# A change to a kernel

A Trainium2 kernel in raw Bass. Each change is traced through the code before it is run; then its result is given, and at the end why.

## The inputs

From the reference program:

~~~python
kernel_name = 'mk_adj_ffn_d1_adj_r2_10da6a'
_drawn_inputs = setup_inputs
def setup_inputs(seed: int=0):
    np.random.seed(seed)
    _w = jnp.asarray
    def _rec_inputs():
        import jax
        import jax.numpy as jnp
        _gk = jax.random.key(seed)
        x = -0.0002928 + 1 * jax.random.normal(jax.random.fold_in(_gk, 1), (128, 64, 128), jnp.float32)
        _a = jax.random.bernoulli(jax.random.fold_in(_gk, 2), 0.125, (64, 64))
        _a = jnp.logical_or(_a, jnp.swapaxes(_a, -1, -2))
        _a = jnp.logical_or(_a, jnp.eye(64, dtype=bool))
        adj = _a.astype(jnp.int32)
        return (x, adj)
    x, adj = _rec_inputs()
    def _L0_gnn_setup():
        import jax, jax.numpy as jnp
        import numpy as np
        ALPHA = 0.2
        key = jax.random.key(seed)
        k1, k2, k3, k4 = jax.random.split(key, 4)
        B, N, Din, Dout = (8, 1024, 128, 128)
        h = jax.random.normal(k1, (B, N, Din), dtype=jnp.float32)
        adj = jax.random.randint(k2, (N, N), 0, 2, dtype=jnp.int32)
        w_bound = float(np.sqrt(6.0 / (Din + Dout)))
        a_bound = float(np.sqrt(6.0 / (2 * Dout + 1)))
        W = jax.random.uniform(k3, (Din, Dout), dtype=jnp.float32, minval=-w_bound, maxval=w_bound)
        a = jax.random.uniform(k4, (2 * Dout, 1), dtype=jnp.float32, minval=-a_bound, maxval=a_bound)
        return {'h': h, 'adj': adj, 'W': W, 'a': a}
    _L0_gnn_all = _L0_gnn_setup()
    _L0_gnn_in = {k: v for k, v in _L0_gnn_all.items() if k in ('W', 'a')}
    del _L0_gnn_all
    def _L0_ffn_setup():
        import jax, jax.numpy as jnp
        import numpy as np
        B, S, D, H, E, K = (8, 4096, 128, 512, 8, 2)
        key = jax.random.key(seed)
        ks = jax.random.split(key, 7)
        s_in = 1.0 / np.sqrt(D)
        s_hid = 1.0 / np.sqrt(H)
        return {'x': jax.random.normal(ks[0], (B, S, D), dtype=jnp.float32), 'Wg': jax.random.uniform(ks[1], (E, D), jnp.float32, -s_in, s_in), 'bg': jax.random.uniform(ks[2], (E,), jnp.float32, -s_in, s_in), 'W1': jax.random.uniform(ks[3], (E, H, D), jnp.float32, -s_in, s_in), 'b1': jax.random.uniform(ks[4], (E, H), jnp.float32, -s_in, s_in), 'W2': jax.random.uniform(ks[5], (E, D, H), jnp.float32, -s_hid, s_hid), 'b2': jax.random.uniform(ks[6], (E, D), jnp.float32, -s_hid, s_hid)}
    _L0_ffn_all = _L0_ffn_setup()
    _L0_ffn_in = {k: v for k, v in _L0_ffn_all.items() if k in ('Wg', 'bg', 'W1', 'b1', 'W2', 'b2')}
    del _L0_ffn_all
    return {'x': x, 'adj': adj, 'L0_gnn_W': _L0_gnn_in['W'], 'L0_gnn_a': _L0_gnn_in['a'], 'L0_ffn_Wg': _L0_ffn_in['Wg'], 'L0_ffn_bg': _L0_ffn_in['bg'], 'L0_ffn_W1': _L0_ffn_in['W1'], 'L0_ffn_b1': _L0_ffn_in['b1'], 'L0_ffn_W2': _L0_ffn_in['W2'], 'L0_ffn_b2': _L0_ffn_in['b2']}
def setup_inputs(seed=0):
    import zlib
    import numpy as np
    out = dict(_drawn_inputs(seed))
    spreads = {}
    factors = {'L0_ffn_b1': 4.006, 'L0_ffn_b2': 3.186}
    for name, (base, spread) in spreads.items():
        noise = np.random.default_rng([zlib.crc32(name.encode()), seed]).standard_normal(out[name].shape)
        drawn = base * np.exp(spread * noise) if base else spread * noise
        out[name] = jnp.asarray(drawn.astype(out[name].dtype))
    for name, factor in factors.items():
        out[name] = (out[name] * factor).astype(out[name].dtype)
    return out
~~~

## The kernel

This version passes the check below. Parts that the changes do not touch are left out, as marked.

~~~python
import concourse.bass as bass
from concourse import mybir
from contextlib import ExitStack
F32 = mybir.dt.float32
F32R = mybir.dt.float32r
BF16 = mybir.dt.bfloat16
I32 = mybir.dt.int32
U32 = mybir.dt.uint32
ALU = mybir.AluOpType
ACT = mybir.ActivationFunctionType
AX = mybir.AxisListType.X
P = 128
NODES = 64
TOKENS = 128 * NODES
D = 128
H = 512
E = 8
SUB = 4
GROUP = SUB * P
GROUPS = TOKENS // GROUP
HC = H // P
WEIGHT, ID = D, D + 1
ROW = D + 2
CAP = TOKENS + GROUP
EPS = 1e-5
SLOPE = 0.2
AHEAD = 4
BATCHES = [slice(0, 1), slice(1, AHEAD)]
BATCH = AHEAD - 1
FULL = TOKENS // GROUP
BUFS = 4
QUADS = 7
POOL_SUMS = 4
PE_SUMS = 7
PE_FIRST = 4
WARM_START, WARM_FIRST = 10, 8
FILL_STEP, FILL_NORM = 3, 8
SURE = 4
SURE_BLOCKS = 2 * SURE
SURE_GROUPS = 11
MOST_BLOCKS = TOKENS * 2 // GROUP + 2 * E
STAGES = 5
MASKED = -1e30
META = 4
LEAD = 2
FIRST = 1
HIGH, LOW = 14, 15
C_IDENT = 0
C_BEFORE = C_IDENT + P
C_EXPERT = C_BEFORE + P
C_BASE = C_EXPERT + 2 * SUB * E
C_TOKEN = C_BASE + SUB * E
C_PAD = C_TOKEN + 2 * SUB
C_FULL = C_PAD + SUB
C_END = C_FULL + FULL
def shape_constants(np):
# ... lines 57 to 59 left out
    c[:, C_EXPERT:C_BASE] = np.tile(np.arange(E), 2 * SUB)
    c[:, C_BASE:C_TOKEN] = np.tile(np.arange(E) * CAP, SUB)
# ... lines 62 to 67 left out
def gnn_moe_kernel(nc, x, adj, w, wt, a, wg_t, bg, w1_t, b1_t, w2_t, b2_t, consts, out):
    ctx = ExitStack()
    with ctx:
        def sb(name, shape, dt=F32):
            return ctx.enter_context(nc.sbuf_tensor(name, shape, dt))
        def sem(name):
            return ctx.enter_context(nc.semaphore(name))
        slots = nc.dram_tensor("expert_slots", [E * CAP + LEAD * GROUP, ROW], F32, kind="Internal").ap()
        moe_rows = nc.dram_tensor("moe_rows", [2 * TOKENS + 2 * GROUP, D], F32, kind="Internal").ap()
# ... lines 77 to 98 left out
        bg_sb = sb("bg_sb", [P, E])
        b1_sb = sb("b1_sb", [P, E, HC])
        b2_sb = sb("b2_sb", [P, E])
        w1_raw = sb("w1_raw", [P, E, H])
        w2_raw = sb("w2_raw", [P, E, HC, D])
        w1_hi = sb("w1_hi", [P, E, H], F32R)
        w1_lo = sb("w1_lo", [P, E, H], F32R)
# ... lines 106 to 179 left out
        def moe_in(k, g):
            free = E if k == 0 else E - 1
            home = ((w1_raw, w2_raw), (w1_hi, w1_lo, w2_hi))[k][g // free][:, g % free]
            return home.bitcast(F32) if len(home.shape) == 2 else home.bitcast(F32).rearrange("p c d -> p (c d)")
        bank = [ctx.enter_context(nc.psum_tensor(f"bank{n}", [P, 512], F32)) for n in range(8)]
# ... lines 185 to 196 left out
        c_bg = sem("c_bg")
        c_b1 = sem("c_b1")
        c_b2 = sem("c_b2")
        c_w1 = sem("c_w1")
        c_w2 = sem("c_w2")
        int_zeros = sem("int_zeros")
        row_zeros = sem("row_zeros")
# ... lines 204 to 267 left out
        met = sem("met")
# ... lines 269 to 295 left out
        yt_ps = sem("yt_ps")
        ys_ok = sem("ys_ok")
        stood = sem("stood")
        sum_ok = sem("sum_ok")
        pe_sum_ok = sem("pe_sum_ok")
        final_ok = sem("final_ok")
        out_ok = sem("out_ok")
        due_met = sem("due_met")
        moe_got, moe_got1 = ([sem(f"{n}{g}") for g in range(GROUPS)] for n in ("moe_got", "moe_got1_"))
        x_in, rows_out = ([sem(f"{n}{q}") for q in range(2)] for n in ("x_in", "rows_out"))
        scattered = [sem(f"scattered{b}") for b in range(BUFS)]
        def tiles(ap):
            return ap[:, :].rearrange("p (t j) -> p t j", t=SUB)
        def later(n):
            return not isinstance(n, int) or n > 0
        def norms(gx):
            return 2 if not isinstance(gx, int) or gx + AHEAD < GROUPS else 1
        pe_groups = range(PE_FIRST, PE_FIRST + PE_SUMS)
        sum_banks = [bank[n] for n in range(8) if n != 5]
        def by_steps(eng, step, end=GROUPS + STAGES - 1):
            def at(t):
                step(t, [t - n if 0 <= t - n < GROUPS else None for n in range(STAGES)], t % 2, t // 2)
            for t in range(end):
                at(t)
        def block_bound(eng, e):
            return eng.value_load(until_i[0:1, e:e + 1], min_val=SURE_BLOCKS + 1, max_val=MOST_BLOCKS)
        def pairs_and_rest(eng):
            eng.wait_ge(pairs_ok, 1)
            return [eng.value_load(until_i[0:1, E + n:E + n + 1], min_val=1, max_val=most) for n, most in ((0, 2 * E), (1, 2))]
        def all_sent(eng, pairs, rest):
            for b in range(2):
                eng.wait_ge(scattered[b], pairs * (16 * SUB) + 16 * SUB * QUADS)
            eng.wait_ge(scattered[2], rest * (16 * SUB) + 16 * SUB * QUADS)
            eng.wait_ge(scattered[3], 16 * SUB * (QUADS + 1))
        def load_block(eng, first_row, i):
            eng.wait_ge(xs_ps, i + FIRST)
            eng.wait_ge(meta_ok, i + FIRST)
            eng.dma_start(xs[:, :, :], slots[bass.ds(first_row, GROUP), :].rearrange("(p s) r -> p s r", s=SUB)
                          ).then_inc(xs_in, 16)
        def sure_row(i):
            return i // 2 * CAP + i % 2 * GROUP
        def rest_row(e):
            return e * CAP + (2 * GROUP if e < SURE else 0)
        block = ctx.enter_context(nc.Block())
        @block.sync
        def _(sp):
            sp.dma_start(a_sb[:, :], a).then_inc(c_a, 16)
            sp.dma_start(cst[:, :], consts).then_inc(c_cst, 16)
            sp.dma_start(x_all[:, 0, :, :], x_groups[0]).then_inc(x_in[0], 16)
            sp.dma_start(wt_sb[:, :], wt).then_inc(c_wt, 16)
            sp.wait_ge(int_zeros, 1)
            sp.dma_start(adj_i[0:NODES, 0:NODES], adj).then_inc(c_adj0, 16)
            sp.dma_start(adj_i[NODES:P, NODES:P], adj).then_inc(c_adj1, 16)
            sp.dma_start(w_sb[:, :], w).then_inc(c_w, 16)
            sp.dma_start(x_all[:, 1, :, :], x_groups[1]).then_inc(x_in[1], 16)
            sp.dma_start(wg_sb[:, :], wg_t).then_inc(c_wg, 16)
            sp.dma_start(bg_sb[:, :], bg.partition_broadcast(P)).then_inc(c_bg, 16)
            with sp.Fori(1, GROUPS // 2) as m:
                for q in range(2):
                    sp.wait_ge(x_in[q], 16 * m)
                    sp.dma_start(x_all[:, bass.ds(2 * m + q, 1), :, :],
                                 x_groups[bass.ds(2 * m + q, 1)].rearrange("g p s d -> p g s d")).then_inc(x_in[q], 16)
            sp.dma_start(w1_raw[:, :, :], w1_t).then_inc(c_w1, 16)
            sp.dma_start(w2_raw[:, :, :, :], w2_t).then_inc(c_w2, 16)
            sp.dma_start(b1_sb[:, :, :], b1_t).then_inc(c_b1, 16)
            sp.dma_start(b2_sb[:, :], b2_t).then_inc(c_b2, 16)
            def pass_on(m, q):
                g = 2 * m + q
                xn2_due, sent, passed = [v if isinstance(v, int) else nc.snap(v) for v in
                                         (SUB * g + SUB, 16 * 2 * SUB * m, 32 * g)]
                sp.wait_ge(xn2_ok, xn2_due)
                if later(m):
                    sp.wait_ge(rows_out[q], sent)
                if later(g):
                    sp.wait_ge(rowx_ok, passed)
                for k in range(2):
                    sp.dma_start(rows[q][:, k, :, 0:D], xn2[q][:, :, :]).then_inc(rowx_ok, 16)
            for q in range(2):
                pass_on(0, q)
            with sp.Fori(1, SURE_GROUPS // 2 + 1) as m:
                for q in range(2):
                    pass_on(m, q)
            pass_on(SURE_GROUPS // 2 + 1, 0)
            load_block(sp, sure_row(0), 0)
            pass_on(SURE_GROUPS // 2 + 1, 1)
            for q in range(2):
                pass_on(GROUPS // 2 - 1, q)
            sp.wait_ge(table_ok, 1)
            bounds = [SURE_BLOCKS]
            for q in range(2):
                sp.wait_ge(rows_out[q], 16 * 2 * SUB * (GROUPS // 2))
            n = sp.value_load(count_i[0:1, E - 1:E], min_val=0, max_val=TOKENS)
            for k in range(LEAD):
                sp.dma_start(slots[bass.ds(n + ((E - 1) * CAP + (k + 1) * GROUP), GROUP), :].rearrange("(p s) r -> p s r", s=SUB),
                             pad_rows[:, (E - 1) % 2, :, :]).then_inc(beyond_out, 16)
            for e in range(E - 1):
                bounds.append(block_bound(sp, e))
                sp.wait_ge(pads_out, 16 * max(e + 1, 2))
                with sp.Fori(bounds[e], bounds[e + 1]) as i:
                    row = nc.s_assert_within((i - bounds[e]) * GROUP + rest_row(e), rest_row(e), (e + 1) * CAP - GROUP,
                                             skip_runtime_bounds_check_because="an expert has at most TOKENS tokens")
                    load_block(sp, row, i)
            bounds.append(block_bound(sp, E - 1))
            sp.wait_ge(pads_out, 16 * E)
            for n in range(LEAD):
                load_block(sp, (E - 1) * CAP + n * GROUP, bounds[E - 1] + n)
            def read_plane(k, g):
                sp.dma_start(moe_in(k, g), moe_groups[k, g]).then_inc((moe_got, moe_got1)[k][g], 16)
            sp.wait_ge(late_ok, 4)
            for k in range(2):
                for h in range(GROUPS // 2):
                    due = bounds[E - 1 + k]
                    if h < GROUPS // 2 - 1:
                        due = sp.value_load(late_i[0:1, h:h + 1, k], min_val=1, max_val=MOST_BLOCKS)
                    sp.wait_ge(landed, due)
                    sp.sem_inc(due_met, 1)
                    for g in (2 * h, 2 * h + 1):
                        read_plane(k, g)
        @block.gpsimd
        def _(pool):
            nc.gpsimd.memset(adj_i[:, :], 0).then_inc(int_zeros, 1)
            nc.gpsimd.memset(pad_rows[:, :, :, :], 0.0).then_inc(row_zeros, 1)
            pool.wait_ge(c_cst, 16)
            pool.wait_ge(row_zeros, 1)
            nc.gpsimd.tensor_copy(pad_rows[:, 0, :, ID].bitcast(I32), cst[:, C_PAD:C_FULL]).then_inc(pads_ok, 1)
            nc.gpsimd.tensor_scalar(pad_rows[:, 1, :, ID].bitcast(I32), cst[:, C_PAD:C_FULL], float(GROUP), None, ALU.add).then_inc(pads_ok, 1)
            pool.wait_ge(pads_ok, 2)
            for q in range(2):
                pool.wait_ge(x_in[q], 16 * (GROUPS // 2))
            for i in range(SURE_BLOCKS):
                nc.gpsimd.dma_start(slots[sure_row(i):sure_row(i) + GROUP, :].rearrange("(p s) r -> p s r", s=SUB),
                                    pad_rows[:, i // 2 % 2, :, :]).then_inc(sure_out, 16)
            pool.wait_ge(sure_out, 16 * SURE_BLOCKS)
            def step(t, groups, q, m):
                gr = groups[4]
                if gr is not None:
                    pool.wait_ge(slot_ok, gr + 1)
                    pool.wait_ge(rowx_ok, 32 * (gr + 1))
                    pool.sem_inc(stood, 1)
                    for k in range(2):
                        for j in range(SUB):
                            nc.gpsimd.indirect_dma_start(
                                out=slots, out_offset=bass.IndirectOffsetOnAxis(
                                    ap=slot_i[q][:, k * SUB + j:k * SUB + j + 1], axis=0),
                                in_=rows[q][:, k, j, :], in_offset=None).then_inc(rows_out[q], 16)
            by_steps(pool, step)
            pairs, rest = pairs_and_rest(pool)
            def send_rows(i, b, landings=()):
                pool.wait_ge(ys_ok, i + (FIRST + 2))
                pool.sem_inc(stood, 1)
                for t in range(SUB):
                    if t == SUB // 2 and landings:
                        for of, sent in landings:
                            pool.wait_ge(scattered[of], sent * (16 * SUB))
                        pool.sem_inc(landed, 1)
                    nc.gpsimd.indirect_dma_start(
                        out=moe_rows, out_offset=bass.IndirectOffsetOnAxis(ap=ysi[b][:, t:t + 1], axis=0),
                        in_=ys[b][:, t, :], in_offset=None).then_inc(scattered[b], 16)
            def pool_sum(g):
                pool.wait_ge(moe_got[g], 16)
                x2 = x_all[:, g, :, :].rearrange("p s d -> p (s d)")
                nc.gpsimd.tensor_tensor(x2, x2, moe_in(0, g), ALU.add).then_inc(pool_sum_ok, 1)
            with pool.Fori(0, QUADS) as m:
                for b in range(BUFS):
                    send_rows(BUFS * m + b, b)
            for b in range(BUFS - 1):
                pool.wait_ge(scattered[b], QUADS * (16 * SUB))
            pool.sem_inc(landed, BUFS * QUADS - 1)
            with pool.Fori(0, pairs) as n:
                send_rows(2 * n + BUFS * QUADS, 0, ((3, QUADS), (1, n + QUADS)))
                send_rows(2 * n + (BUFS * QUADS + 1), 1, ((0, n + (QUADS + 1)),))
            with pool.Fori(0, rest) as r:
                send_rows(2 * pairs + r + BUFS * QUADS, 2, ((1, pairs + QUADS), (2, r + QUADS)))
            send_rows(2 * pairs + rest + BUFS * QUADS, 3)
            pool.wait_ge(scattered[2], (rest + QUADS) * (16 * SUB))
            pool.sem_inc(landed, 1)
            pool_sum(GROUPS - POOL_SUMS)
            pool.wait_ge(scattered[3], (QUADS + 1) * (16 * SUB))
            pool.sem_inc(landed, 1)
            for g in range(GROUPS - POOL_SUMS + 1, GROUPS):
                pool_sum(g)
        @block.scalar
        def _(act):
            nc.scalar.preload_act_table_set("natural_log_exp_and_others")
            act.wait_ge(c_cst, 16)
            nc.scalar.copy(act_scratch[:, :], cst[:, 0:1]).then_inc(yb_ok, FIRST)
            def high_halves(e):
                act.wait_ge(c_w1, 16)
                act.wait_ge(c_w2, 16)
                nc.scalar.copy(w1_hi[:, bass.ds(e, 1), :].rearrange("p e h -> p (e h)"),
                               w1_raw[:, bass.ds(e, 1), :].rearrange("p e h -> p (e h)"))
                nc.scalar.copy(w2_hi[:, bass.ds(e, 1), :, :].rearrange("p e c d -> p (e c d)"),
                               w2_raw[:, bass.ds(e, 1), :, :].rearrange("p e c d -> p (e c d)")).then_inc(hi_ok, 1)
            act.wait_ge(wa_ps, 1)
            nc.scalar.copy(w_a[:, :, :], ps_setup[:, 0:2 * P].rearrange("p (k j) -> p k j", k=2)).then_inc(wa_ok, 1)
            def first_root(b):
                n = BATCHES[b].stop - BATCHES[b].start
                act.wait_ge(var1_ok, b + 1)
                if b > 0:
                    act.wait_ge(rstd1_ok, b)
                nc.scalar.activation(log_v[:, 0:n, :], var1[:, BATCHES[b], :], ACT.Ln).then_inc(log1_ok, 1)
                act.wait_ge(log1_ok, b + 1)
                nc.scalar.activation(root[:, 0:n, :], log_v[:, 0:n, :], ACT.Exp, scale=-0.5).then_inc(root1_ok, 1)
            def gap_exp(gl):
                act.wait_ge(gap_ok, gl + 1)
                nc.scalar.activation(gap_e[:, :], gap[:, :], ACT.Exp).then_inc(gape_ok, 1)
            def softmax_exp(g1):
                act.wait_ge(neg_ok, g1 + 1)
                if later(g1):
                    act.wait_ge(prob_ps, g1)
                for j in range(SUB):
                    nc.scalar.activation(prob[:, j, :], score[:, j, :], ACT.Exp, bias=neg_max[:, j:j + 1],
                                         accum_out=psum_row[:, j:j + 1]).then_inc(exp_ok, 1)
            def turned_prob(g1):
                act.wait_ge(prob_ps, g1 + 1)
                if later(g1):
                    act.wait_ge(av_ps, g1)
                nc.scalar.copy(prob_t[:, :, :], tiles(ps_tp)).then_inc(prob_t_ok, 1)
            def second_root(gx):
                act.wait_ge(var2_ok, gx + 1)
                n = norms(gx)
                nc.scalar.activation(log2_v[:, 0:n, :], var2[:, 0:n, :], ACT.Ln).then_inc(log2_ok, 1)
                act.wait_ge(log2_ok, gx + 1)
                nc.scalar.activation(root2[:, 0:n, :], log2_v[:, 0:n, :], ACT.Exp, scale=-0.5).then_inc(root2_ok, 1)
            def elu_relu(g1):
                act.wait_ge(av_ps, g1 + 1)
                act.wait_ge(inv_ok, g1 + 1)
                if later(g1):
                    act.wait_ge(u_ok, g1)
                for j in range(SUB):
                    last = nc.scalar.activation(hrelu[:, j, :], tiles(ps_av)[:, j, :], ACT.Relu, scale=inv_sum[:, j:j + 1])
                last.then_inc(hrelu_ok, 1)
            def elu_exp(g1):
                for j in range(SUB):
                    last = nc.scalar.activation(hexp[:, j, :], tiles(ps_av)[:, j, :], ACT.Exp, scale=inv_sum[:, j:j + 1])
                last.then_inc(hexp_ok, 1)
            def second_norm(gx, q):
                act.wait_ge(shift_ok, gx + 1)
                if later(gx - 1):
                    act.wait_ge(rowx_ok, 32 * (gx - 1))
                for j in range(SUB):
                    nc.scalar.activation(xn2[q][:, j, :], x_all[:, bass.ds(gx, 1), j, :].rearrange("p g d -> p (g d)"), ACT.Identity, bias=shift[:, j:j + 1],
                                         scale=rstds[:, bass.ds(gx, 1), 0, j]).then_inc(xn2_ok, 1)
            def turned_norm(gx):
                act.wait_ge(xn2_ps, gx + 1)
                if later(gx):
                    act.wait_ge(gate_ps, gx)
                nc.scalar.copy(xn2_t[:, :], ps_t3[:, :]).then_inc(xn2_t_ok, 1)
            def step(t, groups, q, m):
                g0, g1, gx, gl, _ = groups
                if isinstance(t, int) and t == 0:
# ... lines 547 to 579 left out
            def round_x(i):
                act.wait_ge(xs_ps, i + FIRST + 1)
                nc.scalar.copy(xh[:, :], ps_x[:, :]).then_inc(xh_ok, 1)
            def hidden(i, e, c):
                act.wait_ge(h_ps, HC * i + (c + 1))
                nc.scalar.activation(hr[c], ps_h[c][:, :], ACT.Relu, bias=b1_sb[:, e, c:c + 1]
                                     ).then_inc(r_ok, 1)
                if c % 2:
                    nc.scalar.activation(hh[:, c, :], ps_h[c][:, :], ACT.Relu, bias=b1_sb[:, e, c:c + 1]
                                         ).then_inc(hh_odd_ok, 1)
            def result(i, e):
                act.wait_ge(y_ps, i + 1)
                nc.scalar.activation(yb[:, :], ps_y[:, :], ACT.Identity, bias=b2_sb[:, e:e + 1]
                                     ).then_inc(yb_ok, 1)
            def drain():
                last = GROUPS - 1
                softmax_exp(last)
                turned_prob(last)
                second_root(last - 1)
                gap_exp(last - 2)
                elu_relu(last)
                round_x(0)
                elu_exp(last)
                second_norm(last - 1, 0)
                act.wait_ge(rows_out[0], 16 * 2 * SUB * (SURE_GROUPS // 2 + 1))
                act.wait_ge(rows_out[1], 16 * 2 * SUB * (SURE_GROUPS // 2))
                load_block(act, sure_row(1), 1)
                act.wait_ge(c_b1, 16)
                act.wait_ge(c_b2, 16)
                hidden(0, 0, 0)
                turned_norm(last - 1)
                hidden(0, 0, 1)
                second_root(last)
                hidden(0, 0, 2)
                gap_exp(last - 1)
                hidden(0, 0, 3)
                round_x(1)
                load_block(act, sure_row(2), 2)
                second_norm(last, 1)
                turned_norm(last)
                result(0, 0)
                hidden(1, 0, 0)
                hidden(1, 0, 1)
                gap_exp(last)
                hidden(1, 0, 2)
                hidden(1, 0, 3)
                round_x(2)
                load_block(act, sure_row(3), 3)
                result(1, 0)
            def pad(e):
                n = act.value_load(count_i[0:1, e:e + 1], min_val=0, max_val=TOKENS)
                act.dma_start(slots[bass.ds(n + e * CAP, GROUP), :].rearrange("(p s) r -> p s r", s=SUB),
                              pad_rows[:, e % 2, :, :]).then_inc(pads_out, 16)
            by_steps(act, step, GROUPS)
# ... lines 634 to 648 left out
            for e in range(E):
                bounds.append(block_bound(act, e))
                if 0 < e < E - 1:
                    pad(e + 1)
                with act.Fori(bounds[e], bounds[e + 1]) as i:
                    for c in range(HC):
                        hidden(i, e, c)
# ... lines 656 to 668 left out
        def _(dve):
# ... lines 670 to 707 left out
            def first_rstd(b):
                n = BATCHES[b].stop - BATCHES[b].start
                dve.wait_ge(root1_ok, b + 1)
                nc.vector.tensor_tensor(square[:, 0:n, :], root[:, 0:n, :], root[:, 0:n, :], ALU.mult).then_inc(square1_ok, 1)
                dve.wait_ge(square1_ok, 2 * b + 1)
                nc.vector.scalar_tensor_tensor(square[:, 0:n, :], square[:, 0:n, :], -0.5, var1[:, BATCHES[b], :], ALU.mult, ALU.mult
                                               ).then_inc(square1_ok, 1)
                dve.wait_ge(square1_ok, 2 * b + 2)
                nc.vector.scalar_tensor_tensor(rstd1[:, BATCHES[b], :], square[:, 0:n, :], 1.5, root[:, 0:n, :], ALU.add, ALU.mult
                                               ).then_inc(rstd1_ok, 1)
            def add_counts(gr):
                of_floor = isinstance(gr, int) and gr == SURE_GROUPS - 1
                dve.wait_ge(rank_ps, gr + 1)
                dve.wait_ge(base_ok, gr + 1)
                nc.vector.tensor_tensor(rank[:, :, :], ps_rank.rearrange("p (t e) -> p t e", t=SUB),
                                        base[:, :, :], ALU.add).then_inc(rank_ok, 1)
                nc.vector.tensor_tensor(count_f[:, bass.ds(gr + 1, 1), :].rearrange("p g e -> p (g e)"), ps_count,
                                        count_f[:, bass.ds(gr, 1), :].rearrange("p g e -> p (g e)"), ALU.add
                                        ).then_inc(floor_ok if of_floor else count_ok, 1)
                if of_floor:
                    dve.wait_ge(floor_ok, 1)
                    nc.vector.tensor_tensor(count_f[:, SURE_GROUPS, :], count_f[:, SURE_GROUPS, :], floor[:, :], ALU.max
                                            ).then_inc(count_ok, 1)
            def add_bases(gr):
                dve.wait_ge(rank_ok, gr + 1)
                nc.vector.tensor_tensor(slot_p[:, :, :, :], chosen[:, :, :, :],
                                        rank[:, None, :, :].to_broadcast([P, 2, SUB, E]), ALU.mult
                                        ).then_inc(slotp_ok, 1)
                dve.wait_ge(count_ok, gr + 1)
                nc.vector.tensor_tensor(base[:, :, :], count_f[:, bass.ds(gr + 1, 1), :].to_broadcast([P, SUB, E]),
                                        cst[:, C_BASE:C_TOKEN].rearrange("p (t e) -> p t e", t=SUB), ALU.add
                                        ).then_inc(base_ok, 1)
            def write_slots(gr, q, m):
                dve.wait_ge(slotp_ok, gr + 1)
                if later(m - 2):
                    dve.wait_ge(rows_out[q], 16 * 2 * SUB * (m - 2))
                with nc.allow_low_precision(reason="one term of a sum is a slot's number, the others are zero"):
                    nc.vector.tensor_reduce(slot_i[q][:, :], slot_p[:, :, :, :].rearrange("p k t e -> p (k t) e"),
                                            AX, ALU.add).then_inc(slot_ok, 1)
            def elu_sum(gx):
                dve.wait_ge(hrelu_ok, gx + 1)
                dve.wait_ge(hexp_ok, gx + 1)
                nc.vector.scalar_tensor_tensor(u[:, :, :], hrelu[:, :, :], 1.0, hexp[:, :, :], ALU.add, ALU.min
                                               ).then_inc(u_ok, 1)
            def residual(gx):
                dve.wait_ge(u_ok, gx + 1)
                nc.vector.scalar_tensor_tensor(x_all[:, bass.ds(gx, 1), :, :].rearrange("p g s d -> p (g s) d"),
                                               u[:, :, :], -1.0,
                                               x_all[:, bass.ds(gx, 1), :, :].rearrange("p g s d -> p (g s) d"),
                                               ALU.add, ALU.add).then_inc(x2_ok, 1)
            def second_stats(gx):
                dve.wait_ge(x2_ok, gx + 1)
                dve.sem_inc(met, 1)
                for j in range(SUB):
                    last = nc.vector.bn_stats(bn2[:, j, :], x_all[:, bass.ds(gx, 1), j, :].rearrange("p g d -> p (g d)"))
                last.then_inc(stats2_ok, 1)
            def next_tokens(gl):
                if later(gl):
                    dve.wait_ge(rowid_ok, gl)
                    dve.wait_ge(token_ok, gl)
                nc.vector.tensor_scalar(token_f[:, :, :], token_f[:, :, :], float(GROUP), None, ALU.add).then_inc(token_ok, 1)
            def second_var(gx):
# ... lines 770 to 782 left out
                if norms(gx) > 1:
                    nc.vector.tensor_copy(mean1[:, bass.ds(gx + AHEAD, 1), :].rearrange("p g s -> p (g s)"), mv3[:, :, 0]
                                          ).then_inc(mean1_ok, 1)
            def choose(gl):
# ... lines 787 to 811 left out
            def choose_both(gl):
                dve.wait_ge(chosen_ok, gl + 1)
                if later(gl):
                    dve.wait_ge(rank_ps, gl)
                nc.vector.tensor_tensor(chosen_b[:, :, :], chosen[:, 0, :, :], chosen[:, 1, :, :], ALU.add
                                        ).then_inc(chosenb_ok, 1)
            def newton_1(gx):
                dve.wait_ge(root2_ok, gx + 1)
                n = norms(gx)
                nc.vector.tensor_tensor(square2[:, 0:n, :], root2[:, 0:n, :], root2[:, 0:n, :], ALU.mult).then_inc(square2_ok, 1)
            def newton_2(gx):
                n = norms(gx)
                dve.wait_ge(square2_ok, 2 * gx + 1)
                nc.vector.scalar_tensor_tensor(square2[:, 0:n, :], square2[:, 0:n, :], -0.5, var2[:, 0:n, :], ALU.mult, ALU.mult
                                               ).then_inc(square2_ok, 1)
            def newton_3(gx):
                n = norms(gx)
                dve.wait_ge(square2_ok, 2 * gx + 2)
                if later(gx):
                    dve.wait_ge(xn2_ok, SUB * gx)
                nc.vector.scalar_tensor_tensor(rstds[:, bass.ds(gx, 1), 0:n, :].rearrange("p g k s -> p (g k) s"), square2[:, 0:n, :],
                                               1.5, root2[:, 0:n, :], ALU.add, ALU.mult).then_inc(rstd2_ok, 1)
            def second_shift(gx):
                dve.wait_ge(rstd2_ok, gx + 1)
                nc.vector.scalar_tensor_tensor(shift[:, :], mv2[:, :, 0], -1.0,
                                               rstds[:, bass.ds(gx, 1), 0, :].rearrange("p g s -> p (g s)"), ALU.mult, ALU.mult
                                               ).then_inc(shift_ok, 1)
            def gap_sum(gl):
                dve.wait_ge(gape_ok, gl + 1)
                nc.vector.tensor_scalar(gap_1[:, :], gap_e[:, :], 1.0, None, ALU.add).then_inc(gap1_ok, 1)
            def first_weight(gl, q, m):
                if later(m + (q - 2)):
                    dve.wait_ge(rows_out[1 - q], 16 * 2 * SUB * (m + (q - 2)))
                dve.wait_ge(gap1_ok, gl + 1)
                nc.vector.reciprocal(rows[1 - q][:, 0, :, WEIGHT], gap_1[:, :]).then_inc(p1_ok, 1)
            def second_weight(gl, q):
                dve.wait_ge(p1_ok, gl + 1)
                nc.vector.tensor_tensor(rows[1 - q][:, 1, :, WEIGHT], gap_e[:, :], rows[1 - q][:, 0, :, WEIGHT], ALU.mult
                                        ).then_inc(p2_ok, 1)
            def row_ids(gl, q):
                dve.wait_ge(token_ok, gl + 1)
                dve.wait_ge(above_ok, gl + 1)
                nc.vector.scalar_tensor_tensor(rows[1 - q][:, 0, :, ID].bitcast(I32), above[:, :], float(TOKENS), token_f[:, 0, :],
                                               ALU.mult, ALU.add)
                nc.vector.scalar_tensor_tensor(rows[1 - q][:, 1, :, ID].bitcast(I32), above[:, :], -float(TOKENS), token_f[:, 1, :],
                                               ALU.mult, ALU.add).then_inc(rowid_ok, 1)
            def step(t, groups, q, m):
                g0, g1, gx, gl, gr = groups
                if isinstance(t, int) and t == 0:
                    first_stats(0)
                if gr is not None:
                    add_counts(gr)
                    add_bases(gr)
                    write_slots(gr, q, m)
                if gx is not None and norms(gx) > 1:
                    dve.wait_ge(x_in[q], 16 * (m + 2))
                    for j in range(SUB):
                        nc.vector.bn_stats(bn3[:, j, :], x_all[:, bass.ds(gx + AHEAD, 1), j, :].rearrange("p g d -> p (g d)"))
                if gx is not None:
                    elu_sum(gx)
# ... lines 872 to 881 left out
                if g0 is not None:
# ... lines 883 to 887 left out
                    else:
                        dve.wait_ge(rstd2_ok, g0 - AHEAD + 1)
                        dve.wait_ge(mean1_ok, g0 - AHEAD + 1)
                        rstd_of, mean_of = rstds[:, bass.ds(g0 - AHEAD, 1), 1, :], mean1[:, bass.ds(g0, 1), :]
                    if later(g0):
                        dve.wait_ge(xn1_ps, g0)
                    for j in range(SUB):
                        nc.vector.tensor_scalar(xn1[:, j, :], x_all[:, bass.ds(g0, 1), j, :].rearrange("p g d -> p (g d)"),
                                                mean_of[:, :, j], rstd_of[:, :, j],
                                                ALU.subtract, ALU.mult
# ... lines 898 to 931 left out
            def low_halves(e):
                dve.wait_ge(hi_ok, e + 1)
                for lo, raw, hi in ((w1_lo[:, bass.ds(e, 1), :], w1_raw[:, bass.ds(e, 1), :], w1_hi[:, bass.ds(e, 1), :]),
                                    (w2_lo[:, bass.ds(e, 1), :, :], w2_raw[:, bass.ds(e, 1), :, :],
                                     w2_hi[:, bass.ds(e, 1), :, :])):
                    flat = "p e h -> p (e h)" if raw is not None and len(raw.shape) == 3 else "p e c d -> p (e c d)"
                    last = nc.vector.tensor_tensor(lo.rearrange(flat), raw.rearrange(flat), hi.rearrange(flat).bitcast(F32),
                                                   ALU.subtract)
                last.then_inc(lo_ok, 1)
            def low_x(i):
                dve.wait_ge(xh_ok, i + 1)
                nc.vector.tensor_tensor(xl[:, :], ps_x[:, :], xh[:, :].bitcast(F32), ALU.subtract).then_inc(xl_ok, 1)
            def keep_meta(i):
                dve.wait_ge(xs_in, 16 * (i + 1))
                nc.vector.tensor_copy(meta[:, bass.ds(i & (META - 1), 1), :, :].rearrange("p n t k -> p (n t) k"),
                                      xs[:, :, WEIGHT:ROW]).then_inc(meta_ok, 1)
            def weigh(i, b, sent):
                kept = (i + META) & (META - 1)
                dve.wait_ge(meta_ok, i + FIRST + 1)
                dve.wait_ge(yt_ps, i + 2)
                if later(sent):
                    dve.wait_ge(scattered[b], sent * (16 * SUB))
                nc.vector.tensor_tensor(ys[b][:, :, :], tiles(ps_yt), meta[:, bass.ds(kept, 1), :, 0].rearrange("p n t -> p (n t)")
                                        [:, :, None].to_broadcast([P, SUB, D]), ALU.mult)
                nc.vector.tensor_copy(ysi[b][:, :], meta[:, bass.ds(kept, 1), :, 1].rearrange("p n t -> p (n t)").bitcast(I32)
                                      ).then_inc(ys_ok, 1)
            def halve(i, c):
# ... lines 959 to 967 left out
                nc.vector.tensor_tensor(hl[:, c, :], hr[c], hh[:, c, :].bitcast(F32), ALU.subtract
                                        ).then_inc(hl_ok, 1)
            def turn(i, b, sent):
                dve.wait_ge(ys_ok, i + 1 + FIRST)
                for c in range(HC):
                    halve(i + 1, c)
                low_x(i + 2)
                weigh(i, b, sent)
# ... lines 976 to 978 left out
                                        ).then_inc(blocks_ok, 1)
                nc.vector.tensor_copy(count_i[:, :], count_f[:, GROUPS, :])
                dve.wait_ge(blocks_ok, 1)
                nc.vector.tensor_tensor(blocks_r[:, :], blocks_i[:, :], sure[:, :], ALU.subtract).then_inc(blocks_ok, 1)
                dve.wait_ge(blocks_ok, 2)
                nc.vector.tensor_scalar(blocks_m[:, :], blocks_r[:, :], 1.0, None, ALU.max).then_inc(blocks_ok, 1)
                dve.wait_ge(blocks_ok, 3)
                nc.vector.tensor_tensor_scan(until_f[:, :], ones8[:, :], blocks_m[:, :], float(SURE_BLOCKS), ALU.mult, ALU.add).then_inc(blocks_ok, 1)
                dve.wait_ge(blocks_ok, 4)
                nc.vector.tensor_copy(until_i[:, 0:E], until_f[:, :]).then_inc(table_ok, 1)
            def drain():
                t = GROUPS + 1
                q, m = t % 2, t // 2
                last = GROUPS - 1
                add_counts(last - 2)
                add_bases(last - 2)
                write_slots(last - 2, q, m)
                keep_meta(0)
                low_x(0)
                elu_sum(last)
                residual(last)
                second_stats(last)
                next_tokens(last - 1)
                second_var(last)
                halve(0, 0)
                choose(last - 1)
                choose_both(last - 1)
                halve(0, 1)
                newton_1(last)
                newton_2(last)
                newton_3(last)
                second_shift(last)
                gap_sum(last - 1)
                first_weight(last - 1, q, m)
                second_weight(last - 1, q)
                row_ids(last - 1, q)
                halve(0, 2)
                add_counts(last - 1)
                add_bases(last - 1)
                write_slots(last - 1, 1 - q, (t + 1) // 2)
                halve(0, 3)
                low_x(1)
                next_tokens(last)
                choose(last)
                choose_both(last)
                halve(1, 0)
                gap_sum(last)
                halve(1, 1)
                add_counts(last)
                add_bases(last)
                halve(1, 2)
                halve(1, 3)
                low_x(2)
                weigh(0, 0, 0)
                first_weight(last, 1 - q, (t + 1) // 2)
                second_weight(last, 1 - q)
                row_ids(last, 1 - q)
                write_slots(last, q, (t + 1) // 2)
                block_table()
            by_steps(dve, step, GROUPS + 1)
            drain()
            for b in range(1, BUFS):
                turn(b, b, 0)
                if b > 1:
                    low_halves(b)
            nc.vector.tensor_scalar(until_i[:, E:E + 1], until_f[:, E - 1:E], 0.5, 0.75 - FULL, ALU.mult, ALU.add
                                    ).then_inc(blocks_ok, 1)
            dve.wait_ge(blocks_ok, 5)
            nc.vector.tensor_copy(pairs_f[:, :], until_i[:, E:E + 1]).then_inc(blocks_ok, 1)
            dve.wait_ge(blocks_ok, 6)
            nc.vector.scalar_tensor_tensor(blocks_f[:, 0:1], pairs_f[:, :], -2.0, until_f[:, E - 1:E], ALU.mult, ALU.add
                                           ).then_inc(blocks_ok, 1)
            dve.wait_ge(blocks_ok, 7)
            nc.vector.tensor_scalar(until_i[:, E + 1:E + 2], blocks_f[:, 0:1], float(BUFS * QUADS + 1), None, ALU.subtract
                                    ).then_inc(pairs_ok, 1)
            nc.vector.tensor_scalar(late_f[:, :, :], count_f[:, 2:GROUPS:2, E - 2:E], float(GROUP - 1), 1.0 / GROUP, ALU.add, ALU.mult
                                    ).then_inc(late_ok, 1)
            dve.wait_ge(late_ok, 1)
            nc.vector.tensor_scalar(late_i[:, :, :], late_f[:, :, :], 0.5 - 0.5 / GROUP, None, ALU.subtract).then_inc(late_ok, 1)
            dve.wait_ge(late_ok, 2)
            nc.vector.tensor_copy(late_f[:, :, :], late_i[:, :, :]).then_inc(late_ok, 1)
            dve.wait_ge(late_ok, 3)
            nc.vector.tensor_tensor(late_i[:, :, :], late_f[:, :, :], until_f[:, None, E - 3:E - 1].to_broadcast([P, GROUPS // 2 - 1, 2]), ALU.add
                                    ).then_inc(late_ok, 1)
            with dve.Fori(1, BUFS + 1) as m:
                for b in range(BUFS):
                    turn(BUFS * m + b, b, m)
                low_halves(m + 3)
            with dve.Fori(BUFS + 1, QUADS) as m:
                for b in range(BUFS):
                    turn(BUFS * m + b, b, m)
            pairs, rest = pairs_and_rest(dve)
            with dve.Fori(0, pairs) as n:
                for b in range(2):
                    turn(2 * n + (BUFS * QUADS + b), b, n + QUADS)
            with dve.Fori(0, rest) as r:
                turn(2 * pairs + r + BUFS * QUADS, 2, r + QUADS)
            def low_sum(g):
                dve.wait_ge(moe_got[g], 16)
                x2 = x_all[:, g, :, :].rearrange("p s d -> p (s d)")
                nc.vector.tensor_tensor(x2, x2, moe_in(0, g), ALU.add).then_inc(sum_ok, 1)
            for g in range(PE_FIRST):
                low_sum(g)
            weigh(2 * pairs + rest + BUFS * QUADS, 3, QUADS)
            for g in range(PE_FIRST + PE_SUMS, GROUPS - POOL_SUMS):
                low_sum(g)
            for g in range(GROUPS):
                dve.wait_ge(moe_got1[g], 16)
                x2 = x_all[:, g, :, :].rearrange("p s d -> p (s d)")
                low = x2
                if g in pe_groups:
                    dve.wait_ge(pe_sum_ok, g - PE_FIRST + 1)
                    low = sum_banks[g - PE_FIRST][:, :]
                elif g >= GROUPS - POOL_SUMS:
                    dve.wait_ge(pool_sum_ok, g - (GROUPS - POOL_SUMS) + 1)
                else:
                    dve.wait_ge(sum_ok, GROUPS - POOL_SUMS - PE_SUMS)
                nc.vector.tensor_tensor(x2, low, moe_in(1, g), ALU.add).then_inc(final_ok, 1)
        @block.tensor
        def _(pe):
            def warm(n):
                for _ in range(n):
                    nc.tensor.matmul(tiles(ps_tp), ones_b[:, :], ones_b[:, None, :].to_broadcast([P, SUB, P]), start=True, stop=True)
            pe.wait_ge(ones_ok, 1)
            warm(WARM_START)
            pe.wait_ge(c_cst, 16)
            pe.wait_ge(c_wt, 16)
            pe.wait_ge(a_rep_ok, 1)
# ... lines 1107 to 1109 left out
            def fill(tile, n):
                for _ in range(n):
                    nc.tensor.matmul(tiles(tile), ident_b[:, :], mask_b[:, :, :], start=True, stop=True)
            def prob_turns(g1):
                if later(g1):
                    pe.wait_ge(prob_t_ok, g1)
                fill(ps_tp, FILL_STEP)
                for j in range(SUB):
                    pe.wait_ge(exp_ok, SUB * g1 + (j + 1))
                    last = nc.tensor.transpose(tiles(ps_tp)[:, j, :], prob[:, j, :], ident)
                last.then_inc(prob_ps, 1)
            def attend(g1):
                pe.wait_ge(prob_t_ok, g1 + 1)
                pe.wait_ge(wh_ok, g1 + 1)
                if later(g1):
                    pe.wait_ge(hexp_ok, g1)
                for j in range(SUB):
                    last = nc.tensor.matmul(tiles(ps_av)[:, j, :], prob_t[:, j, :], wh[:, j, :], start=True, stop=True)
                last.then_inc(av_ps, 1)
            def rank(gl):
                pe.wait_ge(chosenb_ok, gl + 1)
                if later(gl):
                    pe.wait_ge(count_ok, gl)
                nc.tensor.matmul(ps_rank, before_b[:, :], chosen_b[:, :, :], start=True, stop=False)
                for j in range(SUB - 1):
                    nc.tensor.matmul(ps_rank[:, (j + 1) * E:SUB * E].rearrange("p (t e) -> p t e", e=E), ones_b[:, :],
                                     chosen_b[:, j:j + 1, :].to_broadcast([P, SUB - 1 - j, E]), start=False, stop=False)
                for j in range(SUB):
                    last = nc.tensor.matmul(ps_count, ones_b[:, :], chosen_b[:, j, :], start=False, stop=j == SUB - 1)
                last.then_inc(rank_ps, 1)
            def norm_turns(gx, q):
                for j in range(SUB):
                    pe.wait_ge(xn2_ok, SUB * gx + (j + 1))
                    last = nc.tensor.transpose(tiles(ps_t3)[:, j, :], xn2[q][:, j, :], ident)
                last.then_inc(xn2_ps, 1)
            def gates(gx, tile):
                pe.wait_ge(xn2_t_ok, gx + 1)
                if later(gx):
                    pe.wait_ge(logit_ok, gx)
                else:
                    pe.wait_ge(c_wg, 16)
                for j in range(SUB):
                    last = nc.tensor.matmul(tile[:, j * E:(j + 1) * E], xn2_t[:, j * P:(j + 1) * P], wg_sb[:, :],
                                            start=True, stop=True)
                last.then_inc(gate_ps, 1)
# ... lines 1155 to 1197 left out
            def transpose_x(i):
                pe.wait_ge(xs_in, 16 * (i + 1))
                for t in range(SUB):
                    last = nc.tensor.transpose(ps_x[:, t * P:(t + 1) * P], xs[:, t, 0:D], ident)
                last.then_inc(xs_ps, 1)
            def transpose_y(i):
                pe.wait_ge(yb_ok, i + (FIRST + 1))
                pe.wait_ge(ys_ok, i + (1 + FIRST))
                for t in range(SUB):
                    last = nc.tensor.transpose(ps_yt[:, t * D:(t + 1) * D], yb[:, t * P:(t + 1) * P], ident)
                last.then_inc(yt_ps, 1)
            def hidden(i, e, c):
                chunk = slice(c * P, (c + 1) * P)
                if c == 0:
                    pe.wait_ge(xh_ok, i + 1)
                nc.tensor.matmul(ps_h[c][:, :], w1_hi[:, e, chunk], xh[:, :], start=True, stop=False)
                nc.tensor.matmul(ps_h[c][:, :], w1_lo[:, e, chunk], xh[:, :], start=False, stop=False)
                if c == 0:
                    pe.wait_ge(xl_ok, i + 1)
                nc.tensor.matmul(ps_h[c][:, :], w1_hi[:, e, chunk], xl[:, :], start=False, stop=True
                                 ).then_inc(h_ps, 1)
# ... lines 1219 to 1229 left out
            def expert_block(i, e):
                for c in range(HC):
                    hidden(i, e, c)
                transpose_x(i + 1)
                transpose_y(i - 1)
                for c in range(HC):
                    result(i, e, c)
            def drain():
                last = GROUPS - 1
                prob_turns(last)
                attend(last)
                pe.wait_ge(xn1_t_ok, GROUPS)
                transpose_x(0)
                rank(last - 2)
                pe.wait_ge(lo_ok, 1)
                pe.wait_ge(z_ok, GROUPS)
                hidden(0, 0, 0)
                hidden(0, 0, 1)
                pe.wait_ge(xn2_t_ok, last - 1)
                norm_turns(last - 1, 0)
                hidden(0, 0, 2)
                pe.wait_ge(hexp_ok, GROUPS)
                hidden(0, 0, 3)
                pe.wait_ge(count_ok, last - 1)
                gates(last - 1, ps_gate_late)
                transpose_x(1)
                result(0, 0, 0)
                rank(last - 1)
                result(0, 0, 1)
                norm_turns(last, 1)
                result(0, 0, 2)
                pe.wait_ge(count_ok, last)
                gates(last, ps_gate_late)
                result(0, 0, 3)
                for c in range(HC):
                    hidden(1, 0, c)
                rank(last)
                transpose_x(2)
                transpose_y(0)
                for c in range(HC):
                    result(1, 0, c)
# ... lines 1271 to 1273 left out
            for e in range(1, SURE):
                pe.wait_ge(lo_ok, e + 1)
                with pe.Fori(2 * e, 2 * e + 2) as i:
                    expert_block(i, e)
            pe.wait_ge(table_ok, 1)
            bounds = [SURE_BLOCKS]
            for e in range(E):
                bounds.append(block_bound(pe, e))
                pe.wait_ge(lo_ok, e + 1)
                with pe.Fori(bounds[e], bounds[e + 1]) as i:
                    expert_block(i, e)
            transpose_y(bounds[E] - 1)
# ... lines 1286 to 1292 left out
def kernel(x, adj, L0_gnn_W, L0_gnn_a, L0_ffn_Wg, L0_ffn_bg, L0_ffn_W1, L0_ffn_b1, L0_ffn_W2, L0_ffn_b2):
    import numpy as np
    import concourse.bacc as bacc
    from concourse.bass_utils import run_bass_kernel_spmd
    def laid(v):
        return np.ascontiguousarray(v)
    w1, w2 = np.asarray(L0_ffn_W1), np.asarray(L0_ffn_W2)
    arrays = {
# ... lines 1301 to 1306 left out
        "bg": laid(np.asarray(L0_ffn_bg)),
        "w1_t": laid(w1.transpose(2, 0, 1)),
        "b1_t": laid(np.asarray(L0_ffn_b1).reshape(E, HC, P).transpose(2, 0, 1)),
        "w2_t": laid(w2.reshape(E, D, HC, P).transpose(3, 0, 2, 1)),
        "b2_t": laid(np.asarray(L0_ffn_b2).T),
        "consts": shape_constants(np),
    }
    nc = bacc.Bacc("TRN2", target_bir_lowering=False, num_devices=1)
    aps = {n: nc.dram_tensor(n, v.shape, mybir.dt.from_np(v.dtype), kind="ExternalInput").ap() for n, v in arrays.items()}
    out = nc.dram_tensor("out", (TOKENS, D), F32, kind="ExternalOutput").ap()
# ... lines 1317 to 1320 left out
~~~

## The check

Each version is built for the chip and then run in the instruction-level simulator with its race detector on. The run must end, and the outputs must be finite and agree with the reference within bounds. A version can fail by a data race, a semaphore race, a deadlock, NaN or inf, wrong values, a read of memory that it has not written, or a refusal by the build. The simulator fills memory that was never written with NaN and refuses most reads of bytes that still belong to an earlier tile.

## Change 1, to the kernel above

~~~diff
--- before.py
+++ after.py
@@ -434,6 +434,8 @@
                     pool.sem_inc(stood, 1)
                     for k in range(2):
                         for j in range(SUB):
+                            if k * SUB + j > 1:
+                                pool.wait_ge(rows_out[q], 16 * (2 * SUB * (gr // 2) + k * SUB + j - 1))
                             nc.gpsimd.indirect_dma_start(
                                 out=slots, out_offset=bass.IndirectOffsetOnAxis(
                                     ap=slot_i[q][:, k * SUB + j:k * SUB + j + 1], axis=0),
~~~

### Trace

1. There is one hunk, in the `step` function of the gpsimd queue. Inside the loop over `k` and `j`, sends with `k * SUB + j > 1` are now preceded by `pool.wait_ge(rows_out[q], 16 * (2 * SUB * (gr // 2) + k * SUB + j - 1))`. Only semaphore `rows_out[q]` is touched. No buffer, bank, shape or send operand changes.

2. Does the new expression index the right count? `GROUP` is 512 and `TOKENS` 8192, so `GROUPS` is 16. `by_steps(pool, step)` is a Python loop, so `gr` is the integer t - 4 and the threshold is a constant. Parity `q = t % 2` equals `gr % 2`. Each group sends 8 DMAs of 16 on `rows_out[q]`, and `gr // 2` groups of that parity came before. The base 128 * (gr // 2) is exact.

3. Group 0, with n = `k * SUB + j`: n = 0 and n = 1 issue freely. Before n = 2 the wait is for 16, with two DMAs issued (possible total 32). Before n = 3 it is for 32, with 48 issued; before n = 7, for 96, with 112 issued. Middle group 7: the base is 128 * 3 = 384, so n = 2 waits for 400 with 416 issued. Last group 15: the base is 896, and n = 7 waits for 992 with 1008 issued. Each threshold is one DMA below what has been issued.

4. Can the queue stall for ever? Every threshold is at most the increments of DMAs already issued on the same queue, and those DMAs need nothing from a later gpsimd instruction. The waits are reachable, and the final counts remain 16 * 8 * 8 = 1024 per parity. A hang is excluded.

5. Which increments can meet the wait for 16 before n = 2? Sends 0 and 1 are both in flight with nothing between them, and both carry `.then_inc(rows_out[q], 16)`. The Trainium skill's DMA page states that a DMA's engines finish independently, that DMAs on one engine or queue are not ordered in completion, and that with two in flight on one semaphore a lower threshold can be filled by the later one's early completions. So 16 can be reached by send 1 alone, or by parts of both, while send 0 is unfinished.

6. Could issue order on the gpsimd queue settle it? Issuing send 0 first does not make its completion come first. At n = 3 the wait for 32 has sends 0, 1 and 2 as contributors: once 16 has been met by either of the first two, the remainder can come from send 2 or from the unfinished one. The ambiguity recurs at every n from 2 to 7 in every group.

7. Is there another wait on `rows_out[q]` that could have fixed the contributors? `write_slots` has `dve.wait_ge(rows_out[q], 16 * 2 * SUB * (m - 2))`, and m - 2 is `gr // 2`; the gpsimd queue waits for `slot_ok` at `gr + 1` before any send. That settles earlier groups of the parity at the full base count, so they cannot leak in. It says nothing about the eight sends of the current group.

8. Do the printed neighbours use partial counts in this way? `pass_on` waits for `rows_out[q]` at whole groups, and `first_weight` likewise at 128 * (m + q - 2). In `send_rows`, the `landings` entry (2, r + QUADS) is awaited with two new sends on `scattered[2]` in flight, which looks similar. There, however, `weigh` waits for `scattered[2]` at the same `sent * (16 * SUB)` before raising `ys_ok`, and the gpsimd queue waits for `ys_ok` before those sends, so the value was already reached and only old increments can have met it. No such prior wait exists for the thresholds of step 3.

9. Does any data depend on the new waits? The rows go to distinct slots, and sources `rows[q]` and `slot_i[q]` are reused only after waits for whole groups. Values would therefore be unharmed: no data race, NaN or unwritten read follows. The wait is an ordinary instruction on its engine, so a build refusal has no visible cause.

10. Weighing: the only fault is that the new wait, already at `gr = 0` and n = 2, can be met by either of two unordered DMA increments. The check counts such a wait as a semaphore race even when the result would be right. The failure should appear at the first sends of group 0. Some doubt remains over whether the detector takes indirect DMAs of one queue as completing in order, which the skill page does not grant.

Verdict before the run: it fails with a semaphore race (chance of passing: 10 in 100).

### Result

The version failed with a semaphore race.

~~~text
SemaphoreRace: Pool (I-673) waits for semaphore $248 rows_out0 >= 16, which can be met by Pool (I-667) (incremented it to 16) and also by Pool (I-670) (incremented it to 32): on hardware the wait may pass after either.
~~~

## Trying a fix

Steps 5 and 6 found this fault. The message's wait, Pool (I-673) for `rows_out0 >= 16`, is the added one before the third send of group 0; I-667 and I-670 are the two sends ahead of it, either able to meet it. Waiting for both closes it, after each pair.

~~~diff
--- before.py
+++ after.py
@@ -435,6 +435,6 @@
                     for k in range(2):
                         for j in range(SUB):
-                            if k * SUB + j > 1:
-                                pool.wait_ge(rows_out[q], 16 * (2 * SUB * (gr // 2) + k * SUB + j - 1))
+                            if k * SUB + j > 1 and j % 2 == 0:
+                                pool.wait_ge(rows_out[q], 16 * (2 * SUB * (gr // 2) + k * SUB + j))
                             nc.gpsimd.indirect_dma_start(
                                 out=slots, out_offset=bass.IndirectOffsetOnAxis(
~~~

Within a group, waits now stand before sends 2, 4 and 6, for 32, 64 and 96 above the base. Each counts every increment issued so far on its semaphore, and later ones follow the wait on the same queue. At most two sends of a group stay in flight. The totals remain 1024 per parity, so the whole-group waits elsewhere keep their counts. A deadlock is unlikely, since each awaited send is already issued; only a hidden second fault remains a risk. Chance of passing: 94 in 100.

The patched version passed the check.

The run confirms that the patched waits pass the check; the patched version was not run on a chip. The patch cures the fault and keeps a throttle: each wait now counts both sends of a pair. It gives up the sliding window, since sends 2, 4 and 6 start only when both sends before them have landed, and sends 3, 5 and 7 have no wait of their own. No other printed wait needs mending.

## Why change 1 failed

The deciding rule is in the message and in the Trainium skill's DMA page: DMAs are not ordered in completion, and when two in flight share one semaphore, a lower threshold can pass on the later one's early increments. Before the change, the printed waits on `rows_out` were at whole groups.

On a chip the wait could pass early, but the printed code lets no access rest on the partial count: `slot_i[q]` and `rows[q]` are reused after waits for whole groups. The data would be unharmed (not run); only the checker objects.

The trace in hindsight. The verdict was right. Steps 5 and 6 decided it, and both hold. The thresholds of step 3 and the total of 1024 per parity hold when recounted. The result settles step 10's doubt: the detector does not take these two indirect DMAs of one queue as completing in order. Step 8's comparison with `landings` was a side check; the kernel before the change and the patched version both pass the check with those waits.

To carry over. When a throttle is added between DMAs that share one semaphore, check whether its threshold is below the sum of all increments issued so far; if two of them are in flight, a count above what earlier waits have already settled and below that sum names neither.
